# A change to a kernel

A Trainium2 kernel in raw Bass. Each change is traced through the code before it is run; then its result is given, and at the end why.

## The inputs

The reference program's inputs, by name, type and shape:

~~~text
x: float32 [8, 512, 320]
ctx_2048: float32 [8, 1601, 512]
fside_Bx4x4_0: float32 [8, 4, 4]
L0_xattn_w_q: float32 [320, 320]
L0_xattn_w_k: float32 [512, 320]
L0_xattn_w_v: float32 [512, 320]
L0_xattn_w_k_ip: float32 [512, 320]
L0_xattn_w_v_ip: float32 [512, 320]
L0_xattn_w_out: float32 [320, 320]
L0_xattn_b_out: float32 [320]
~~~

## The kernel

This version passes the check below. Parts that the changes do not touch are left out, as marked.

~~~python
import numpy as np
import concourse.bass as bass
from concourse import mybir
from contextlib import ExitStack
FP32 = mybir.dt.float32
F32R = mybir.dt.float32r
ALU = mybir.AluOpType
ACT = mybir.ActivationFunctionType
AX = mybir.AxisListType
B, S, D, C = 8, 512, 320, 512
HEADS, DH = 20, 16
TOKENS = 1601
IPT = 8
TEXT = TOKENS - IPT
KEYS = 1600
GH = 4
NG = HEADS // GH
GR = GH * DH
CT = C // 128
QT = S // 128
FULL = KEYS // 128
TAIL = KEYS - FULL * 128
TAILV = TEXT - FULL * 128
KT = FULL + 1
HALF = KEYS // 2
# ... lines 26 to 31 stand in the diff
SIDES = 2
SIDE = 128 // SIDES
HEADS_IN_TURN = (2, 0, 3, 1)
RING = 3
EXPS = FULL * GH + GH // 2
BLOCKS = (0, 0, 1)
# ... lines 38 to 40 left out
BANKS = 3
VISITS = FULL * GH // BANKS + 1
ROUNDS = VISITS
LEAD = 3
CHUNKS = FULL // 4
WIDE = 512
PAIRS = GH // SIDES * QT
# ... lines 48 to 50 left out
SCALE = float(DH) ** -0.5
# ... lines 52 to 54 left out
V_FIRST = 11
PV_AT = {0: FULL, 2: 0, 3: 1, 4: 2, 6: 3, 7: 4, 8: 5, 10: 6, 11: 7, 12: 8, 14: 9, 15: 10, 16: 11}
NEG_AT = 14
def work_plan(first, last):
    plan = {}
    def put(g, piece, total, *turns):
        at = 0
        for v, count in turns:
            assert (g, v) not in plan
            plan[g, v] = (piece, (at, at + count, total))
            at += count
        assert at == total
    put(0, ("Q", 2), 3, (0, 3))
    put(0, ("K", 3, 0), 4, (1, 3), (2, 1))
    put(0, ("K", 3, 1), 4, (3, 1), (4, 1), (5, 2))
    if not first:
        put(0, ("V", 9), 4, (6, 1), (7, 1), (8, 2))
# ... lines 72 to 78 stand in the diff
    if not first:
        put(1, ("OUT", 0), 4, (6, 2), (7, 2))
# ... lines 81 to 98 stand in the diff
        put(2, ("K", 5, 0), 4, (6, 1), (7, 1), (8, 2))
        put(2, ("V", 1), 4, (9, 3), (10, 1))
        put(2, ("K", 5, 1), 4, (11, 1), (12, 1), (13, 2))
        put(2, ("V", 2), 4, (15, 2), (16, 2))
        put(3, ("Q", 5), 3, (0, 3))
        put(3, ("V", 3), 4, (1, 3), (2, 1))
        put(3, ("K", 6, 0), 4, (3, 1), (4, 1), (5, 2))
# ... lines 106 to 119 stand in the diff
def ends(turn):
# ... lines 121 to 127 stand in the diff
        for v in range(VISITS):
            if v == NEG_AT and not (last and g == NG - 1):
                order["NEG", g + 1] = len(order)
            piece, turn = plan.get((g, v), (None, None))
            if begins(turn):
                order[piece] = len(order)
    return order
# ... lines 135 to 144 stand in the diff
PRO_ROUNDS = [(0, r) for r in range(1, ROUNDS)] + [(0, 0)] + [(1, r) for r in range(LEAD)]
SECOND_HALF = SIDES * CHUNKS * QT // BANKS + 1
PRO = [piece for piece, turn, _ in PRO_PLAN if begins(turn)]
PRO_ORDER = {p: n for n, p in enumerate(PRO)}
FIRST_WORK = len(work_order(True, False))
LOOP_WORK = len(work_order(False, False))
def tiles_at(v):
    return range(v * BANKS, min(EXPS, (v + 1) * BANKS))
def round_at(group_no, v):
    r = v + LEAD
    n = group_no + 1 + r // ROUNDS
    return (n, r % ROUNDS) if n < B * NG else (None, None)
def v_slot(b, t):
# ... lines 158 to 168 stand in the diff
            return ctx.enter_context(nc.sbuf_tensor(name, shape, dt))
        def sem(name):
            return ctx.enter_context(nc.semaphore(name))
        wq = sb("wq", [128, 3, D])
        wk = sb("wk", [128, CT, D])
# ... lines 174 to 180 stand in the diff
        box = sb("box", [128, B, 4, 4])
        inside = sb("inside", [128, B, QT, 4])
        cmp = sb("cmp", [128, B, QT, 4])
# ... lines 184 to 186 left out
        xt = sb("xt", [128, 3, S])
        xres = sb("xres", [128, QT, D])
        k_full = sb("k_full", [128, 2, CHUNK])
# ... lines 190 to 196 stand in the diff
        probs = sb("probs", [128, PROB_RING, GH, S])
        probs_tail = sb("probs_tail", [128, GH // 2, S])
        tile_max = sb("tile_max", [128, PAIRS, CHUNKS + 1, SIDES])
# ... lines 200 to 202 left out
        zero = sb("zero", [128, 1])
        o_sum = sb("o_sum", [128, S])
        sums = sb("sums", [128, GH * S // 128])
# ... lines 206 to 214 stand in the diff
        ip_max = sb("ip_max", [128, QT, HEADS])
        ip_sum = sb("ip_sum", [128, QT, HEADS])
        early = probs[:, :, :, :].rearrange("p a h n -> p (a h n)")
# ... lines 218 to 223 stand in the diff
        work_bank = ctx.enter_context(nc.psum_tensor("work_bank", [128, 512], FP32))
        weights_ip_loaded = sem("weights_ip_loaded")
        wv_ip_loaded = sem("wv_ip_loaded")
        head_loaded = sem("head_loaded")
        start_loaded = [sem(f"start_loaded{ct}") for ct in range(CT)]
# ... lines 229 to 235 left out
        consts_loaded = sem("consts_loaded")
# ... lines 237 to 243 left out
        stack_cleared = sem("stack_cleared")
# ... lines 245 to 251 left out
        stack_loaded = [sem(f"stack_loaded{slot}") for slot in range(RING)]
# ... lines 253 to 256 left out
        max_scores = sem("max_scores")
        max_taken = sem("max_taken")
        max_third_taken = sem("max_third_taken")
# ... lines 260 to 262 left out
        sums_loaded = sem("sums_loaded")
        recips_ready = sem("recips_ready")
        recips_stored = sem("recips_stored")
# ... lines 266 to 272 stand in the diff
        ip_exp_sum = sem("ip_exp_sum")
        work_full = sem("work_full")
        work_empty = sem("work_empty")
        out_stored = sem("out_stored")
        def work_number(b, piece, first, last):
            local = work_order(first, last)[piece]
            if first:
                return len(PRO) + local
            return b * LOOP_WORK + (len(PRO) + FIRST_WORK - LOOP_WORK + local)
# ... lines 282 to 298 left out
        def exact(ap):
            return ap.bitcast(F32R)
        def loads_of(n):
            return ((n // RING + 1) * LOADS - (0 if n % RING else LOADS - SIDES * len(BLOCKS))) * 16
        block = ctx.enter_context(nc.Block())
        @block.sync
        def _(sp):
# ... lines 306 to 310 left out
            def store_q(n):
                sp.wait_ge(q_step, n * 2 + 2)
                for half in range(2):
                    sp.dma_start(scratch_q[n % RING, :, :, half * QHALF:(half + 1) * QHALF].rearrange("a r n -> r a n"),
                                 q_parts[half * GR:(half + 1) * GR, :, :]).then_inc(q_stored, 16)
            def slot_free(n):
                if n >= RING:
                    sp.wait_ge(scores_ready, (n - RING + 1) * EXPS)
            def k_side(n, side):
                return scratch_k[n % RING].rearrange("a (i s c) n -> s a i c n", s=SIDES, c=GH // SIDES)[side]
            def load_k(n):
                sp.wait_ge(k_stored, (n + 1) * 32)
                slot = n % RING
# ... lines 324 to 330 stand in the diff
                    for block, part in enumerate(BLOCKS):
                        row = side * SIDE + block * DH
                        sp.dma_start(k_tail[row:row + DH, slot, :, side * TAIL:(side + 1) * TAIL],
                                     k_side(n, side)[part][:, :, FULL * 128:KEYS]).then_inc(tail_loaded[slot], 16)
            def load_first_k(c):
                sp.wait_ge(k_stored, 32)
# ... lines 337 to 344 stand in the diff
                for side in range(SIDES):
                    src = scratch_q[slot].rearrange("a (i s c) n -> s a i c n", s=SIDES, c=GH // SIDES)[side]
                    row = side * SIDE
# ... lines 348 to 350 left out
            def load_x(b):
                sp.dma_start(xt[:, 0:2, :], x_t[b, 0:256, :].rearrange("(c p) n -> p c n", p=128)).then_inc(x_loaded, 16)
                sp.dma_start(xt[0:64, 2, :], x_t[b, 256:D, :]).then_inc(x_loaded, 16)
            def pack(group_no, g, out_done):
# ... lines 355 to 357 left out
                for h in range(GH):
                    row = (g % 2) * GR + h * DH
# ... lines 360 to 363 left out
            def load_ctx_half(c):
                chunk = lambda a: a.rearrange("p (f c n) -> p f c n", f=2, c=2)[:, :, c, :]
                for ct in range(CT):
                    sp.dma_start(chunk(ctxt[:, ct, :]), chunk(ctx_t[0, ct * 128:(ct + 1) * 128, :]))\
                      .then_inc(ctx_loaded if c else start_loaded[ct], 16)
# ... lines 369 to 371 left out
            sp.dma_start(wq[:, 0:2, :], w_q[0:256, :].rearrange("(c p) n -> p c n", p=128)).then_inc(wq_loaded, 16)
            sp.dma_start(wq[0:64, 2, :], w_q[256:D, :]).then_inc(wq_loaded, 16)
# ... lines 374 to 387 stand in the diff
            sp.dma_start(wout[:, 0:2, :], w_out[0:256, :].rearrange("(c p) n -> p c n", p=128)).then_inc(wout_loaded, 16)
            sp.dma_start(wout[0:64, 2, :], w_out[256:D, :]).then_inc(wout_loaded, 16)
            sp.dma_start(wout[96:97, 2, :], b_out.unsqueeze(0)).then_inc(wout_loaded, 16)
            sp.wait_ge(wout_end_cleared, 1)
            for h in range(GH):
                row = (NG - 1) * GR + h * DH
                sp.dma_start(wout_end[h * 32:h * 32 + DH, :], w_out[row:row + DH, :]).then_inc(wout_end_loaded, 16)
# ... lines 395 to 423 left out
            end = len(PRO) + FIRST_WORK + (B - 2) * LOOP_WORK + len(work_order(False, True))
# ... lines 425 to 428 left out
        def _(pe):
            def strips(rows):
                return [(at, min(32, rows - at)) for at in range(0, rows, 32)]
            def k_piece(g, c, ct_range, place=work_bank):
# ... lines 433 to 442 left out
                if ct_range[-1] == CT - 1:
                    last.then_inc(work_full, 1)
            def q_piece(g, ct_range, place=work_bank):
                for ct in ct_range:
                    for half in range(2):
                        for at, rows in strips(GR):
                            dims = (g % NG) * GR + at
                            last = nc.tensor.matmul(place[half * GR + at:half * GR + at + rows, 0:QHALF],
                                                    wq[:, ct, dims:dims + rows], xt[:, ct, half * QHALF:(half + 1) * QHALF],
# ... lines 452 to 466 stand in the diff
                        for at, rows in strips(128):
                            key = t * 128 + at
                            last = nc.tensor.matmul(place[at:at + rows, 0:D], ctxt[:, ct, key:key + rows], wv[:, ct, :],
# ... lines 470 to 501 left out
            def spread_sums():
                for h in range(GH):
                    row = h * 32 + DH
# ... lines 505 to 507 left out
            def negative_piece(group_no):
                pe.wait_ge(neg_step, group_no * 3 + 3)
                nc.tensor.matmul(work_bank[0:NEGS, 0:128], neg_parts[:, :], ident_f[:, :], start=True, stop=True)\
                  .then_inc(work_full, 1)
            def work(b, piece, turn, first, last):
                number = lambda p: work_number(b, p, first, last)
                kind = piece[0]
                if begins(turn):
                    pe.wait_ge(work_empty, number(piece))
                if kind == "K":
                    k_piece(piece[1], piece[2], range(turn[0], turn[1]))
                elif kind == "Q":
# ... lines 520 to 527 stand in the diff
                    v_piece(piece[1], range(turn[0], turn[1]))
                elif kind == "OUT":
# ... lines 530 to 558 left out
                elif kind == "TB":
# ... lines 560 to 563 left out
                    last_mm.then_inc(work_full, 1)
            def begin_round(n, r):
                if n == 0 and r == 1:
                    pe.wait_ge(head_loaded, LOADS * 16)
                if r == (0 if n else SECOND_HALF):
                    pe.wait_ge(stack_loaded[n % RING], loads_of(n))
                if n == 0:
                    taken = r - 2 if r else ROUNDS - 1
                else:
# ... lines 573 to 578 stand in the diff
                    pe.wait_ge(max_third_taken, taken)
            def max_tile(n, r, k):
                i, slot = (r - 1) * BANKS + k, n % RING
                side, at, chunk = i % SIDES, i // (SIDES * CHUNKS), i // SIDES % CHUNKS
                c, t = at // QT, at % QT
                stack = slice(side * SIDE, side * SIDE + STACK)
                nc.tensor.matmul(round_place(n, r)[:, k, :], exact(q_stack[stack, slot, c, t * 128:(t + 1) * 128]),
                                 exact(k_stack[stack, slot, c, chunk * WIDE:(chunk + 1) * WIDE]),
# ... lines 587 to 600 stand in the diff
                if r == 0:
                    max_rest(n)
# ... lines 603 to 608 left out
            def exp_tile(n, at):
                slot, bank = n % RING, exp_place(n, at)
# ... lines 611 to 621 left out
                if at < FULL * GH:
                    kt, j = at // GH, at % GH
                    side, c = side_of(HEADS_IN_TURN[j])
                    stack = slice(side * SIDE, side * SIDE + ROWS)
# ... lines 626 to 631 left out
            def pv_tile(group_no, kt):
                b, g = group_no // NG, group_no % NG
                pe.wait_ge(probs_ready, group_no * EXPS + min(EXPS, (kt + 1) * GH))
                if kt == 0:
                    pe.wait_ge(o_read, group_no)
                for h in range(GH):
                    head = g * GH + h
                    p = probs[:, kt % PROB_RING, h, :] if kt < FULL else probs_tail[:, side_of(h)[1], :]
                    last = nc.tensor.matmul(pv_bank[h * 32:h * 32 + VW, :],
                                            v_ones[:, v_slot(b, kt), head * VW:(head + 1) * VW], p,
                                            start=(kt == 0), stop=(kt == FULL))
# ... lines 643 to 653 stand in the diff
                    for ct in range(CT):
                        last = nc.tensor.matmul(place[0:rows, m * 64:(m + 1) * 64],
                                                wv_ip[:, ct, m * 128:m * 128 + rows], ctx_ip[:, ct, :],
                                                start=(ct == 0), stop=(ct == CT - 1))
                last.then_inc(work_full, 1)
            rounds = iter(PRO_ROUNDS)
            for piece, turn, beside in PRO_PLAN:
                number = PRO_ORDER[piece]
                place = piece_place(number)
# ... lines 663 to 665 left out
                if piece[0] == "K":
                    if piece == ("K", 0, 1):
                        pe.wait_ge(ctx_loaded, CT * 16)
                    k_piece(piece[1], piece[2], range(turn[0], turn[1]), place)
                elif piece[0] == "Q":
                    pe.wait_ge(wq_loaded, 32)
                    pe.wait_ge(x_loaded, 32)
                    pe.wait_ge(cleared, 3)
                    q_piece(piece[1], range(turn[0], turn[1]), place)
# ... lines 675 to 682 stand in the diff
                elif piece[0] == "V":
                    pe.wait_ge(wv_loaded, 16)
# ... lines 685 to 691 stand in the diff
                    max_round(n, r)
                    if r:
# ... lines 694 to 738 left out
        def _(act):
            def copy(dst, src):
                return nc.scalar.activation(dst, src, ACT.Copy)
# ... lines 742 to 793 left out
            def o_copy(group_no):
                act.wait_ge(pv_done, (group_no + 1) * KT)
                act.wait_ge(o_packed, group_no * 64)
                copy(o_sum[:, :], pv_bank[:, :]).then_inc(o_read, 1)
            for ct in range(CT):
                act.dma_start(wk[:, ct, :], w_k[ct * 128:(ct + 1) * 128, :]).then_inc(start_loaded[ct], 16)
            for piece in PRO:
                number = PRO_ORDER[piece]
                place = piece_place(number)
                if piece[0] == "K":
                    k_copy(piece[1], piece[2], number, place)
                elif piece[0] == "Q":
# ... lines 806 to 823 stand in the diff
                    v_copy(0, piece[1], number, place)
                elif piece[0] == "NEG":
                    negative_copy(0, number, True)
            def body(b, first, last):
                plan = work_plan(first, last)
                for g in range(NG):
                    group_no = b * NG + g
                    for v in range(VISITS):
                        for at in exp_turn(group_no, v):
                            exp_tile(group_no, at)
                        if v == 0 and group_no:
# ... lines 835 to 841 stand in the diff
                        if not ends(turn):
                            continue
                        kind, number = piece[0], work_number(b, piece, first, last)
# ... lines 845 to 853 left out
                        elif kind == "WB":
                            act.wait_ge(work_full, number + 1)
                            copy(wout[0:64, 3, :], work_bank[0:64, 0:D])
                            copy(wout[64:96, 2, :], work_bank[64:96, 0:D]).then_inc(work_empty, 1)
                        elif kind == "TA":
                            act.wait_ge(work_full, number + 1)
                            copy(o_t[:, 3, :], work_bank[:, :]).then_inc(work_empty, 1)
                        elif kind == "TB":
                            act.wait_ge(work_full, number + 1)
                            copy(o_t[64:96, 2, :], work_bank[64:96, :]).then_inc(work_empty, 1)
            batches(body)
# ... lines 865 to 877 stand in the diff
                else:
# ... lines 879 to 886 stand in the diff
                at = i % (SIDES * CHUNKS)
                dve.wait_ge(max_scores, count - 1)
                nc.vector.reduce_max(flat[:, at:at + 2], place[:, 0:2, :], AX.X).then_inc(max_taken, 1)
                dve.wait_ge(max_scores, count)
                nc.vector.reduce_max(flat[:, at + 2:at + 3], place[:, 2, :], AX.X).then_inc(max_third_taken, 1)
            def negative_parts(group_no):
                parts = neg_parts[:, :].rearrange("p (s a m) -> p s a m", s=SIDES, a=PARTS)
                dve.wait_ge(max_taken, (group_no + 1) * ROUNDS)
                dve.wait_ge(max_third_taken, (group_no + 1) * (ROUNDS - 1))
# ... lines 896 to 898 left out
                nc.vector.tensor_copy(exact(parts[:, :, 0, :]), neg_max[:, :, :]).then_inc(neg_step, 1)
                dve.wait_ge(neg_step, group_no * 3 + 2)
                nc.vector.tensor_tensor(exact(parts[:, :, 1, :]), neg_max[:, :, :], parts[:, :, 0, :], ALU.subtract)\
                  .then_inc(neg_step, 1)
            def invert_sums(group_no):
# ... lines 904 to 914 stand in the diff
                    dve.wait_ge(ip_step, b * 5 + 1)
                    nc.vector.reduce_max(ip_max[:, :, :], scores, AX.X).then_inc(ip_step, 1)
                elif step == 2:
                    dve.wait_ge(ip_step, b * 5 + 2)
                    nc.vector.tensor_tensor(scores, scores, spread(ip_max), ALU.subtract).then_inc(ip_step, 1)
                elif step == 3:
                    dve.wait_ge(ip_exp, b + 1)
                    nc.vector.reduce_sum(ip_sum[:, :, :], scores, AX.X).then_inc(ip_exp_sum, 1)
                elif step == 4:
                    dve.wait_ge(ip_exp_sum, b + 1)
                    nc.vector.reciprocal(ip_max[:, :, :], ip_sum[:, :, :]).then_inc(ip_step, 1)
                else:
                    dve.wait_ge(ip_step, b * 5 + 4)
                    nc.vector.tensor_tensor(p_ip[:, :, :].rearrange("p q (h t) -> p q h t", t=IPT), scores, spread(ip_max), ALU.mult)\
                      .then_inc(ip_step, 1)
# ... lines 930 to 935 left out
            nc.vector.memset(zero[:, :], 0.0).then_inc(cleared, 1)
# ... lines 937 to 939 left out
            nc.vector.memset(q_stack[:, :, :, :], 0.0).then_inc(stack_cleared, 1)
            nc.vector.memset(k_tail[:, :, :, :], 0.0).then_inc(mask_step, 1)
            dve.wait_ge(mask_step, 1)
            for side in range(SIDES):
# ... lines 944 to 949 stand in the diff
            v = v_ones[:, V_RING, :].rearrange("p (g s c d) -> p g s c d", s=SIDES, c=GH // SIDES, d=VW)
            nc.vector.memset(v_ones[:, 0:V_RING, DH:HEADS * VW:VW], 1.0).then_inc(cleared, 1)
            for side in range(SIDES):
# ... lines 953 to 959 stand in the diff
                place = grid_sb[:, axis, :].unsqueeze(1).unsqueeze(3).to_broadcast([128, B, QT, 4])
                limit = box[:, :, :, corner].unsqueeze(2).to_broadcast([128, B, QT, 4])
                nc.vector.tensor_tensor((cmp if n else inside)[:, :, :, :], place, limit, op).then_inc(mask_step, 1)
                step += 1
                dve.wait_ge(mask_step, step)
# ... lines 965 to 983 left out
            def body(b, first, last):
                plan = work_plan(first, last)
                for g in range(NG):
                    group_no = b * NG + g
                    for v in range(VISITS):
                        n, r = round_at(group_no, v)
                        if n is not None:
# ... lines 991 to 1006 stand in the diff
            batches(body)
            end = len(PRO) + FIRST_WORK + (B - 2) * LOOP_WORK + len(work_order(False, True))
            dve.wait_ge(spread_done, 1)
            dve.wait_ge(o_scaled, B * NG - 1)
            def invert_end(t):
                cols = slice(t * 128, (t + 1) * 128)
                nc.vector.reciprocal(r_wide[:, cols], work_bank[:, cols]).then_inc(spread_inverted, 1)
# ... lines 1014 to 1025 left out
        def _(pool):
            def split_k(n, c, number):
# ... lines 1028 to 1030 left out
                part = k_parts[:, :, c * CHUNK:(c + 1) * CHUNK]
# ... lines 1032 to 1034 left out
                nc.gpsimd.tensor_tensor(exact(part[:, 1, :]), k_full[:, c, :], part[:, 0, :], ALU.subtract).then_inc(k_split, 1)
            def split_q(n, number):
                pool.wait_ge(work_empty, number + 1)
                pool.wait_ge(q_stored, n * 32)
                nc.gpsimd.tensor_tensor(exact(q_parts[:, 0, :]), q_full[:, :], zero[:, :].to_broadcast([128, QHALF]), ALU.add)\
# ... lines 1040 to 1050 stand in the diff
                                        own_v_sb[:, :].unsqueeze(1).unsqueeze(3).to_broadcast([128, 2, 8, IPT]), ALU.mult)
                nc.gpsimd.tensor_tensor(vip_own[0:64, 2, 0:GH, :], src[0:64, 2, :].unsqueeze(1).to_broadcast([64, GH, IPT]),
                                        own_v_sb[0:64, 0:GH].unsqueeze(2).to_broadcast([64, GH, IPT]), ALU.mult).then_inc(vip_ready, 1)
            def load_sums(group_no):
                pool.wait_ge(o_read, group_no + 1)
                pool.dma_start(sums[:, :], o_sum[DH:128:32, :]).then_inc(sums_loaded, 16)
# ... lines 1057 to 1061 left out
            def scale_o(group_no):
                pool.wait_ge(r_wide_loaded, (group_no + 1) * 16)
                nc.gpsimd.tensor_tensor(o_sum[:, :], o_sum[:, :], r_wide[:, :], ALU.mult).then_inc(o_scaled, 1)
            def load_ctx(b):
                n = (b - 1) * NG + NG // 2 + 1
                pool.wait_ge(stack_loaded[n % RING], loads_of(n))
                for c in range(CT):
                    pool.dma_start(ctxt[:, c, :], ctx_t[b, c * 128:(c + 1) * 128, :]).then_inc(ctx_next_loaded, 16)
# ... lines 1070 to 1076 stand in the diff
            pool.dma_start(box[:, :, :, :].rearrange("p b m k -> p (b m k)"),
                           boxes.rearrange("b m k -> (b m k)").partition_broadcast(128)).then_inc(consts_loaded, 16)
            nc.gpsimd.memset(k_stack[SIDE + SIDE // 2:128, :, :, :], 1.0).then_inc(stack_end_cleared, 1)
            pool.wait_ge(stack_end_cleared, 1)
            pool.wait_ge(cleared, 1)
            split_k(0, 0, PRO_ORDER["K", 0, 0])
            pool.dma_start(ctx_ip, ctx_ip_t.rearrange("(c p) n -> p c n", p=128)).then_inc(weights_ip_loaded, 16)
            pool.dma_start(wk_ip, w_k_ip.rearrange("(c p) n -> p c n", p=128)).then_inc(weights_ip_loaded, 16)
# ... lines 1085 to 1096 stand in the diff
                number = lambda piece: work_number(b, piece, first, last)
# ... lines 1098 to 1103 stand in the diff
                        if n == 1 and group_no:
                            spread_recips(group_no - 1)
# ... lines 1106 to 1116 left out
                        scale_o(group_no - 1)
                    if g == 1:
# ... lines 1119 to 1127 stand in the diff
    import concourse.bacc as bacc
    from concourse.bass_utils import run_bass_kernel_spmd
    x, ctx = np.asarray(x), np.asarray(ctx_2048)
# ... lines 1131 to 1135 left out
    rows = np.arange(128)[:, None]
# ... lines 1137 to 1139 left out
    arrays = {
        "x": x,
        "x_t": x.transpose(0, 2, 1),
        "ctx_t": text.transpose(0, 2, 1),
# ... lines 1144 to 1150 stand in the diff
        "w_k_ip": dims_first(L0_xattn_w_k_ip),
        "w_v_ip": L0_xattn_w_v_ip, "w_out": L0_xattn_w_out, "b_out": L0_xattn_b_out,
    }
# ... lines 1154 to 1163 left out
~~~

## The check

Each version is built for the chip and then run in the instruction-level simulator with its race detector on. The run must end, and the outputs must be finite and agree with the reference within bounds. A version can fail by a data race, a semaphore race, a deadlock, NaN or inf, wrong values, a read of memory that it has not written, or a refusal by the build. The simulator fills memory that was never written with NaN and refuses most reads of bytes that still belong to an earlier tile. The race detector takes semaphore waits and drains, with what follows from them, as order. Queue order serves between TensorE's matmuls and transposes, except in the row-tile case below; on another engine it does not order a compute instruction's write after an earlier compute instruction's read, whatever the distance. It also counts as data races, when nothing orders them, two engines on one PSUM bank and 32-partition quadrant, reads included; two matmuls from different row tiles of one tiling mode into one bank and quadrant; and two Pool instructions in which different Q7 cores both read or both write the same 16 partitions, the cores being counted from each operand's start partition. A wait on an engine's compute instruction covers its earlier compute instructions. Most reads of SBUF or PSUM bytes last written under another tensor's name are refused, padding included.

## Change 1, to the kernel above

~~~diff
--- before.py
+++ after.py
@@ -26,6 +26,10 @@
 CHUNK = HALF // 2
 QHALF = S // 2
 VW = DH + 1
+WITH_AGAIN = TEXT + 1
+REST = WITH_AGAIN - KEYS // 512 * 512
+WITH_IP = REST + IPT
+IN_BANK = 512 // WITH_IP
 PARTS = 2
 STACK = 3 * DH
 ROWS = STACK + PARTS
@@ -72,7 +76,6 @@
         put(0, ("V", 10), 4, (9, 3), (10, 1))
     put(0, ("V", 11), 4, (11, 2), (12, 2))
     put(0, ("V", 12), 4, (13, 4))
-    put(0, ("IP", 2), 1, (16, 1))
     put(1, ("Q", 3), 3, (0, 3))
     put(1, ("K", 4, 0), 4, (1, 3), (2, 1))
     put(1, ("K", 4, 1), 4, (3, 1), (4, 1), (5, 2))
@@ -81,18 +84,16 @@
         put(1, ("OUT", 1), 4, (8, 1), (9, 3))
         put(1, ("OUT", 2), 4, (10, 2), (11, 2))
         put(1, ("OUT", 3), 4, (12, 1), (13, 3))
-    put(1, ("IP", 3), 1, (16, 1))
     put(2, ("Q", 4), 3, (0, 3))
-    put(2, ("IP", 4), 1, (1, 1))
     put(2, ("WA",), 1, (2, 1))
     put(2, ("WB",), 1, (3, 1))
     if last:
-        put(3, ("TA",), 4, (12, 4))
-        put(3, ("TB",), 4, (13, 4))
+        put(4, ("TA",), 4, (6, 4))
+        put(4, ("TB",), 4, (7, 4))
         for t in range(QT):
             put(4, ("OUT_EARLY", t), 4, (8 + 2 * t, 2), (9 + 2 * t, 2))
     else:
-        put(3, ("TA",), 4, (16, 4))
+        put(4, ("TA",), 4, (15, 4))
         put(4, ("TB",), 4, (16, 4))
     if not last:
         put(2, ("V", 0), 4, (4, 1), (5, 3))
@@ -106,14 +107,12 @@
         put(3, ("V", 4), 4, (6, 1), (7, 1), (8, 2))
         put(3, ("K", 6, 1), 4, (9, 3), (10, 1))
         put(3, ("V", 5), 4, (11, 1), (12, 1), (13, 2))
-        put(3, ("IP", 5), 1, (14, 1))
         put(4, ("Q", 6), 3, (0, 3))
         put(4, ("V", 6), 4, (1, 3), (2, 1))
         put(4, ("K", 7, 0), 4, (3, 1), (4, 1), (5, 2))
         put(4, ("V", 7), 4, (6, 1), (7, 1), (8, 2))
         put(4, ("K", 7, 1), 4, (9, 3), (10, 1))
         put(4, ("V", 8), 4, (11, 1), (12, 1), (13, 2))
-        put(4, ("IP", 6), 1, (14, 1))
     return plan
 def begins(turn):
     return turn is not None and turn[0] == 0
@@ -121,7 +120,8 @@
     return turn is not None and turn[1] == turn[2]
 SPLITS = tuple((("Q", g + 2), ("K", g + 3, 0), ("K", g + 3, 1)) for g in range(NG))
 INVERT_AT = 4
-SOFTMAX_AT = (3, 5, 6, 9, 10, 11)
+SOFTMAX_AT = ((3, 15), (3, 16), (4, 0), (4, 3), (4, 4), (4, 5))
+IP_EXP_AT = (4, 1)
 def work_order(first, last):
     plan, order = work_plan(first, last), {}
     for g in range(NG):
@@ -135,10 +135,10 @@
 ALL = (0, 4, 4)
 HALVES = ((0, 2, 4), (2, 4, 4))
 PRO_PLAN = [(p, ALL, 0) for p in (("K", 0, 0), ("K", 1, 0), ("K", 0, 1))] + [(("Q", 0), (0, 3, 3), 0), (("K", 1, 1), ALL, 0)]
-PRO_PLAN += [(p, ALL, 0) for p in (("V", 0), ("V", 1), ("KIP",), ("V", 2), ("IP", 0))] + [(("Q", 1), (0, 3, 3), 0)]
+PRO_PLAN += [(p, ALL, 0) for p in (("V", 0), ("V", 1), ("KIP",), ("V", 2))] + [(("Q", 1), (0, 3, 3), 0)]
 TWO_PLACES = len(PRO_PLAN)
-PRO_PLAN += [(("VIP",), ALL, 1), (("IP", 1), ALL, 1)]
-PRO_PLAN += [(("V", t), half, 1) for t in range(3, V_FIRST - 1) for half in HALVES]
+PRO_PLAN += [(("VIP",), ALL, 1)]
+PRO_PLAN += [(("V", t), half, 1 + (t == 3 and half[0] == 0)) for t in range(3, V_FIRST - 1) for half in HALVES]
 PRO_PLAN += [(("V", V_FIRST - 1), HALVES[0], 1), (("V", V_FIRST - 1), HALVES[1], 0)]
 PRO_PLAN += [(("NEG", 0), ALL, 0)] + [(("K", 2, c), half, 1 - c * n) for c in range(2) for n, half in enumerate(HALVES)]
 assert sum(n for _, _, n in PRO_PLAN) == ROUNDS + LEAD
@@ -158,11 +158,12 @@
     return (b * FULL + t) % V_RING if t < FULL else V_RING
 def side_of(head):
     return head // 2, head % 2
-def cross_attention(nc, x, x_t, ctx_t, ctx_ip_t, boxes, grid, own_k_rows, own_v_rows, ident, w_q, w_k, w_v, w_k_ip, w_v_ip,
+def cross_attention(nc, x, x_t, ctx_t, ctx_ip_t, boxes, grid, own_v_rows, ident, w_q, w_k, w_v, w_k_ip, w_v_ip,
                     w_out, b_out, out):
     scratch_k = nc.dram_tensor("scratch_k", (RING, PARTS, GR, KEYS), FP32, kind="Internal").ap()
     scratch_q = nc.dram_tensor("scratch_q", (RING, PARTS, GR, S), FP32, kind="Internal").ap()
     scratch_r = nc.dram_tensor("scratch_r", (GH, S), FP32, kind="Internal").ap()
+    scratch_ip = nc.dram_tensor("scratch_ip", (PARTS, GR, NG * B * IPT), FP32, kind="Internal").ap()
     ctx = ExitStack()
     with ctx:
         def sb(name, shape, dt=FP32):
@@ -174,7 +175,6 @@
         wv = sb("wv", [128, CT, D])
         wout = sb("wout", [128, 4, D])
         wout_end = sb("wout_end", [128, D])
-        own_k_sb = sb("own_k_sb", [128, 8])
         own_v_sb = sb("own_v_sb", [128, 8])
         ident_f = sb("ident_f", [128, 128])
         grid_sb = sb("grid_sb", [128, 2, QT])
@@ -190,7 +190,8 @@
         k_parts = sb("k_parts", [128, PARTS, HALF])
         q_full = sb("q_full", [128, QHALF])
         q_parts = sb("q_parts", [128, PARTS, QHALF])
-        k_stack = sb("k_stack", [128, RING, GH // SIDES, KEYS])
+        k_stack = sb("k_stack", [128, RING, GH // SIDES, WITH_AGAIN + IPT])
+        ip_stack = sb("ip_stack", [128, GH // SIDES, NG, B * IPT])
         k_tail = sb("k_tail", [128, RING, GH // SIDES, SIDES * TAIL])
         q_stack = sb("q_stack", [128, RING, GH // SIDES, S])
         v_ones = sb("v_ones", [128, V_RING + 1, HEADS * VW])
@@ -206,9 +207,7 @@
         recips = sb("recips", [128, GH * S // 128])
         r_wide = sb("r_wide", [128, S])
         o_t = sb("o_t", [128, 4, S])
-        kip = sb("kip", [128, NG, B * IPT])
         vip = sb("vip", [128, 3, B * IPT])
-        kip_own = sb("kip_own", [128, NG, 8, IPT])
         vip_own = sb("vip_own", [128, 3, 8, IPT])
         s_ip = sb("s_ip", [128, QT, HEADS * IPT])
         p_ip = sb("p_ip", [128, QT, HEADS * IPT])
@@ -218,6 +217,9 @@
         wk_ip = early[:, 0:CT * D].rearrange("p (c n) -> p c n", c=CT)
         wv_ip = early[:, CT * D:2 * CT * D].rearrange("p (c n) -> p c n", c=CT)
         ctx_ip = early[:, 2 * CT * D:2 * CT * D + CT * B * IPT].rearrange("p (c n) -> p c n", c=CT)
+        at_kip = 2 * CT * D + CT * B * IPT
+        kip = early[0:GR, at_kip:at_kip + NG * B * IPT]
+        kip_parts = early[0:GR, at_kip + NG * B * IPT:at_kip + (1 + PARTS) * NG * B * IPT].rearrange("p (a n) -> p a n", a=PARTS)
         exp_bank = ctx.enter_context(nc.psum_tensor("exp_bank", [128, BANKS, 512], FP32))
         max_bank = ctx.enter_context(nc.psum_tensor("max_bank", [128, BANKS, 512], FP32))
         pv_bank = ctx.enter_context(nc.psum_tensor("pv_bank", [128, 512], FP32))
@@ -266,7 +268,10 @@
         r_wide_loaded = sem("r_wide_loaded")
         o_scaled = sem("o_scaled")
         o_packed = sem("o_packed")
-        kip_ready = sem("kip_ready")
+        kip_split = sem("kip_split")
+        kip_stored = sem("kip_stored")
+        ip_stack_loaded = sem("ip_stack_loaded")
+        ip_placed = sem("ip_placed")
         vip_ready = sem("vip_ready")
         ip_step = sem("ip_step")
         ip_exp = sem("ip_exp")
@@ -324,7 +329,8 @@
                 for side in range(SIDES):
                     for block, part in enumerate(BLOCKS):
                         row = side * SIDE + block * DH
-                        sp.dma_start(k_stack[row:row + DH, slot, :, :], k_side(n, side)[part]).then_inc(stack_loaded[slot], 16)
+                        sp.dma_start(k_stack[row:row + DH, slot, :, 0:WITH_AGAIN], k_side(n, side)[part][:, :, 0:WITH_AGAIN])\
+                          .then_inc(stack_loaded[slot], 16)
             def load_tail(n):
                 slot = n % RING
                 for side in range(SIDES):
@@ -337,8 +343,18 @@
                 for side in range(SIDES):
                     for block, part in enumerate(BLOCKS):
                         row = side * SIDE + block * DH
-                        sp.dma_start(k_stack[row:row + DH, 0, c, :], k_side(0, side)[part][:, c, :])\
+                        sp.dma_start(k_stack[row:row + DH, 0, c, 0:WITH_AGAIN], k_side(0, side)[part][:, c, 0:WITH_AGAIN])\
                           .then_inc(stack_loaded[0] if c else head_loaded, 16)
+            def store_ip():
+                sp.wait_ge(kip_split, 2)
+                sp.dma_start(scratch_ip.rearrange("a r n -> r a n"), kip_parts).then_inc(kip_stored, 16)
+            def load_ip():
+                sp.wait_ge(kip_stored, 16)
+                for side in range(SIDES):
+                    src = scratch_ip.rearrange("a (i s c) n -> s a i c n", s=SIDES, c=GH // SIDES)[side]
+                    for block, part in enumerate(BLOCKS):
+                        row = side * SIDE + block * DH
+                        sp.dma_start(ip_stack[row:row + DH, :, :, :].rearrange("p c g n -> p c (g n)"), src[part]).then_inc(ip_stack_loaded, 16)
             def load_q(n, loaded):
                 sp.wait_ge(q_stored, (n + 1) * 32)
                 slot = n % RING
@@ -374,14 +390,16 @@
             sp.dma_start(wv[:, :, :], w_v.rearrange("(c p) n -> p c n", p=128)).then_inc(wv_loaded, 16)
             store_k(0)
             store_q(0)
-            sp.wait_ge(stack_cleared, 4)
+            sp.wait_ge(stack_cleared, 5)
             sp.wait_ge(stack_end_cleared, 1)
             load_first_k(0)
             load_q(0, head_loaded)
             load_first_k(1)
             load_tail(0)
+            store_ip()
             store_k(1)
             store_q(1)
+            load_ip()
             load_k(1)
             load_q(1, stack_loaded[1])
             load_tail(1)
@@ -452,15 +470,6 @@
                                                     start=(ct == 0), stop=(ct == 2))
                 if ct_range[-1] == 2:
                     last.then_inc(work_full, 1)
-            def ip_piece(g, q_number, kip_count, place=work_bank):
-                pe.wait_ge(work_empty, q_number + 1)
-                pe.wait_ge(kip_ready, kip_count)
-                for n in range(2):
-                    for at, rows in strips(128):
-                        last = nc.tensor.matmul(place[at:at + rows, n * 64:(n + 1) * 64],
-                                                q_full[:, n * 128 + at:n * 128 + at + rows],
-                                                kip_own[:, g % NG, :, :].rearrange("p h t -> p (h t)"), start=True, stop=True)
-                last.then_inc(work_full, 1)
             def v_piece(t, ct_range, place=work_bank):
                 for ct in ct_range:
                     if t < FULL:
@@ -520,8 +529,6 @@
                     if piece[1] == 5 and begins(turn):
                         pe.wait_ge(x_next_loaded, (b + 1) * 32)
                     q_piece(piece[1], range(turn[0], turn[1]))
-                elif kind == "IP":
-                    ip_piece(piece[1], number(("Q", piece[1])), b + (2 if piece[1] >= NG else 1))
                 elif kind == "V":
                     if piece[1] == 0 and begins(turn):
                         pe.wait_ge(ctx_next_loaded, (b + 1) * CT * 16)
@@ -573,6 +580,8 @@
                     taken = n * ROUNDS + r
                 if taken > 0:
                     pe.wait_ge(max_taken, taken)
+                if r == 0:
+                    pe.wait_ge(max_third_taken, max(n, 1) * (ROUNDS - 1))
             def begin_third(n, r):
                 taken = n * (ROUNDS - 1) + r - 1 if n else r - 2
                 if taken > 0:
@@ -587,14 +596,17 @@
                                  start=True, stop=True).then_inc(max_scores, 1)
             def max_rest(n):
                 slot = n % RING
-                for at in range(PAIRS):
-                    c, t = at // QT, at % QT
+                pe.wait_ge(ip_placed, n + 1)
+                for turn in range(PAIRS):
                     for side in range(SIDES):
+                        at = turn if side else (turn - 1) % PAIRS
+                        c, t = at // QT, at % QT
+                        bank, col = (side, at) if at < IN_BANK else (SIDES, side)
                         stack = slice(side * SIDE, side * SIDE + STACK)
-                        mm = nc.tensor.matmul(max_bank[:, side, at * TAIL:(at + 1) * TAIL],
+                        mm = nc.tensor.matmul(max_bank[:, bank, col * WITH_IP:(col + 1) * WITH_IP],
                                               exact(q_stack[stack, slot, c, t * 128:(t + 1) * 128]),
-                                              exact(k_stack[stack, slot, c, CHUNKS * WIDE:KEYS]), start=True, stop=True)
-                        if at == PAIRS - 1:
+                                              exact(k_stack[stack, slot, c, CHUNKS * WIDE:CHUNKS * WIDE + WITH_IP]), start=True, stop=True)
+                        if turn == PAIRS - 1:
                             mm.then_inc(max_scores, 1)
             def max_round(n, r):
                 begin_round(n, r)
@@ -643,11 +655,9 @@
                 last.then_inc(pv_done, 1)
             def ip_keys(place):
                 for g in range(NG):
-                    for half in range(2):
-                        for ct in range(CT):
-                            last = nc.tensor.matmul(place[half * GR:(half + 1) * GR, g * 64:(g + 1) * 64],
-                                                    wk_ip[:, ct, g * GR:(g + 1) * GR], ctx_ip[:, ct, :],
-                                                    start=(ct == 0), stop=(ct == CT - 1))
+                    for ct in range(CT):
+                        last = nc.tensor.matmul(place[0:GR, g * 64:(g + 1) * 64], wk_ip[:, ct, g * GR:(g + 1) * GR], ctx_ip[:, ct, :],
+                                                start=(ct == 0), stop=(ct == CT - 1))
                 last.then_inc(work_full, 1)
             def ip_values(place):
                 for m, rows in enumerate((128, 128, 64)):
@@ -675,8 +685,6 @@
                 elif piece[0] == "KIP":
                     pe.wait_ge(weights_ip_loaded, 32)
                     ip_keys(place)
-                elif piece[0] == "IP":
-                    ip_piece(piece[1], PRO_ORDER["Q", piece[1]], 1, place)
                 elif piece[0] == "VIP":
                     pe.wait_ge(wv_ip_loaded, 16)
                     ip_values(place)
@@ -685,7 +693,7 @@
                     v_piece(piece[1], range(turn[0], turn[1]), place)
                 else:
                     pe.wait_ge(cleared, 9)
-                    pe.wait_ge(consts_loaded, 80)
+                    pe.wait_ge(consts_loaded, 64)
                     negative_piece(0)
                 for _ in range(beside):
                     n, r = next(rounds)
@@ -806,18 +814,11 @@
                     q_copy(piece[1], number, place)
                 elif piece[0] == "KIP":
                     act.wait_ge(work_full, number + 1)
-                    copy(kip[:, :, :].rearrange("p g n -> p (g n)"), place[:, 0:D]).then_inc(work_empty, 1)
+                    copy(kip, place[0:GR, 0:D]).then_inc(work_empty, 1)
                 elif piece[0] == "VIP":
                     act.wait_ge(work_full, number + 1)
                     copy(vip[:, 0:2, :].rearrange("p m n -> p (m n)"), place[:, 0:128])
                     copy(vip[0:64, 2, :], place[0:64, 128:192]).then_inc(work_empty, 1)
-                elif piece[0] == "IP":
-                    act.wait_ge(work_full, number + 1)
-                    src = place[:, 0:128].rearrange("p (n f m) -> p n f m", n=2, f=2)
-                    for half in range(2):
-                        last = nc.scalar.activation(s_ip[:, half * 2:half * 2 + 2, piece[1] * 32:(piece[1] + 1) * 32], src[:, :, half, :],
-                                                    ACT.Copy, scale=SCALE)
-                    last.then_inc(work_empty, 1)
                 elif piece[0] == "V":
                     if piece[1] == 0:
                         act.wait_ge(cleared, 9)
@@ -835,7 +836,7 @@
                             o_copy(group_no - 1)
                         if v == NEG_AT and group_no + 1 < B * NG:
                             negative_copy(group_no + 1, work_number(b, ("NEG", g + 1), first, last), False)
-                        if (g, v) == (2, 8):
+                        if (g, v) == IP_EXP_AT:
                             act.wait_ge(ip_step, b * 5 + 3)
                             nc.scalar.activation(s_ip[:, :, :], s_ip[:, :, :], ACT.Exp).then_inc(ip_exp, 1)
                         piece, turn = plan.get((g, v), (None, None))
@@ -865,13 +866,6 @@
             o_copy(B * NG - 1)
         @block.vector
         def _(dve):
-            def ip_scale(g, number):
-                dve.wait_ge(work_full, number + 1)
-                src = work_bank[:, 0:128].rearrange("p (n f m) -> p n f m", n=2, f=2)
-                for half in range(2):
-                    last = nc.vector.tensor_scalar(
-                        s_ip[:, half * 2:half * 2 + 2, (g % NG) * 32:(g % NG + 1) * 32], src[:, :, half, :], SCALE, None, ALU.mult)
-                last.then_inc(work_empty, 1)
             def take_max(n, r):
                 if n == 0:
                     count = r * BANKS if r else EXPS
@@ -879,8 +873,15 @@
                     count = n * EXPS + SIDES + r * BANKS
                 if r == 0:
                     dve.wait_ge(max_scores, count)
-                    nc.vector.reduce_max(tile_max[:, :, CHUNKS, :].rearrange("p q s -> p s q"),
-                                         max_bank[:, 0:SIDES, :].rearrange("p s (q k) -> p s q k", k=TAIL), AX.X).then_inc(max_taken, 1)
+                    head = max_bank[:, 0:SIDES, 0:IN_BANK * WITH_IP].rearrange("p s (q k) -> p s q k", k=WITH_IP)
+                    end = max_bank[:, SIDES, 0:SIDES * WITH_IP].rearrange("p (s k) -> p s k", k=WITH_IP)
+                    nc.vector.reduce_max(tile_max[:, 0:IN_BANK, CHUNKS, :].rearrange("p q s -> p s q"), head[:, :, :, 0:REST], AX.X)
+                    nc.vector.reduce_max(tile_max[:, IN_BANK, CHUNKS, :], end[:, :, 0:REST], AX.X)
+                    g = n % NG
+                    to = s_ip[:, :, g * GH * IPT:(g + 1) * GH * IPT].rearrange("p t (s c k) -> p c s t k", s=SIDES, c=GH // SIDES)
+                    nc.vector.tensor_scalar(to[:, 0, :, :, :], head[:, :, 0:QT, REST:WITH_IP], SCALE, None, ALU.mult)
+                    nc.vector.tensor_scalar(to[:, 1, :, 0:QT - 1, :], head[:, :, QT:IN_BANK, REST:WITH_IP], SCALE, None, ALU.mult)
+                    nc.vector.tensor_scalar(to[:, 1, :, QT - 1, :], end[:, :, REST:WITH_IP], SCALE, None, ALU.mult).then_inc(max_taken, 1)
                     return
                 i, place = (r - 1) * BANKS, round_place(n, r)
                 flat = tile_max[:, i // (SIDES * CHUNKS), :, :].rearrange("p k s -> p (k s)")
@@ -904,11 +905,11 @@
                 dve.wait_ge(sums_loaded, (group_no + 1) * 16)
                 dve.wait_ge(recips_stored, group_no * 16)
                 nc.vector.reciprocal(recips[:, :], sums[:, :]).then_inc(recips_ready, 1)
-            def ip_softmax(b, step, number):
+            def ip_softmax(b, step):
                 scores = s_ip[:, :, :].rearrange("p q (h t) -> p q h t", t=IPT)
                 spread = lambda a: a[:, :, :].unsqueeze(3).to_broadcast([128, QT, HEADS, IPT])
                 if step == 0:
-                    dve.wait_ge(work_empty, number + 1)
+                    dve.wait_ge(max_taken, (b * NG + NG - 1) * ROUNDS + 1)
                     m = mask[:, b, :, :].unsqueeze(2).to_broadcast([128, QT, HEADS, IPT])
                     nc.vector.tensor_tensor(scores, scores, m, ALU.add).then_inc(ip_step, 1)
                 elif step == 1:
@@ -944,6 +945,7 @@
                 rows = slice(side * SIDE + SIDE // 2, (side + 1) * SIDE)
                 nc.vector.memset(k_tail[rows, :, :, side * TAIL:(side + 1) * TAIL], 1.0).then_inc(stack_cleared, 1)
             nc.vector.memset(k_stack[SIDE // 2:SIDE, :, :, :], 1.0).then_inc(stack_cleared, 1)
+            nc.vector.memset(ip_stack[:, :, :, :], 0.0).then_inc(stack_cleared, 1)
             nc.vector.memset(pv_bank[:, :], 0.0).then_inc(cleared, 1)
             nc.vector.memset(v_ones[:, V_RING, :], 0.0).then_inc(mask_step, 1)
             dve.wait_ge(mask_step, 2)
@@ -953,7 +955,7 @@
                 nc.vector.memset(v[side * TAIL:side * TAIL + TAILV, :, side, :, DH], 1.0).then_inc(cleared, 1)
             nc.vector.memset(o_t[96:97, 2, :], 1.0).then_inc(cleared, 1)
             nc.vector.memset(neg_parts[:, :], 0.0).then_inc(cleared, 1)
-            dve.wait_ge(consts_loaded, 80)
+            dve.wait_ge(consts_loaded, 64)
             tests = ((0, 0, ALU.is_ge), (1, 1, ALU.is_ge), (0, 2, ALU.is_le), (1, 3, ALU.is_le))
             step = 2
             for n, (axis, corner, op) in enumerate(tests):
@@ -991,16 +993,14 @@
                             take_max(n, r)
                             if r == ROUNDS - 1:
                                 negative_parts(n)
-                        if g == 2 and v in SOFTMAX_AT:
-                            ip_softmax(b, SOFTMAX_AT.index(v), work_number(b, ("IP", 4), first, last))
+                        if (g, v) in SOFTMAX_AT:
+                            ip_softmax(b, SOFTMAX_AT.index((g, v)))
                         if v == INVERT_AT and group_no:
                             invert_sums(group_no - 1)
                         piece, turn = plan.get((g, v), (None, None))
                         if ends(turn):
                             number = work_number(b, piece, first, last)
-                            if piece[0] == "IP":
-                                ip_scale(piece[1], number)
-                            elif piece[0] == "OUT":
+                            if piece[0] == "OUT":
                                 out_add(b, piece[1], number, work_bank[:, 0:D])
                             elif piece[0] == "OUT_EARLY":
                                 out_add(B, piece[1], number, work_bank[:, 0:D])
@@ -1040,11 +1040,20 @@
                   .then_inc(q_step, 1)
                 pool.wait_ge(q_step, n * 2 + 1)
                 nc.gpsimd.tensor_tensor(exact(q_parts[:, 1, :]), q_full[:, :], q_parts[:, 0, :], ALU.subtract).then_inc(q_step, 1)
-            def own_k(b):
-                src = kip[:, :, b * IPT:(b + 1) * IPT].unsqueeze(2).to_broadcast([128, NG, 8, IPT])
-                nc.gpsimd.tensor_tensor(kip_own[:, :, :, :], src,
-                                        own_k_sb[:, :].unsqueeze(1).unsqueeze(3).to_broadcast([128, NG, 8, IPT]), ALU.mult)\
-                  .then_inc(kip_ready, 1)
+            def split_kip():
+                pool.wait_ge(work_empty, PRO_ORDER["KIP",] + 1)
+                nc.gpsimd.tensor_tensor(exact(kip_parts[:, 0, :]), kip, zero[0:GR, :].to_broadcast([GR, NG * B * IPT]), ALU.add)\
+                  .then_inc(kip_split, 1)
+                pool.wait_ge(kip_split, 1)
+                nc.gpsimd.tensor_tensor(exact(kip_parts[:, 1, :]), kip, kip_parts[:, 0, :], ALU.subtract).then_inc(kip_split, 1)
+            def place_ip(n):
+                if n > RING:
+                    pool.wait_ge(max_taken, (n - RING) * ROUNDS + 1)
+                elif n == RING:
+                    pool.wait_ge(max_taken, ROUNDS)
+                b, g = n // NG, n % NG
+                nc.gpsimd.tensor_tensor(exact(k_stack[:, n % RING, :, WITH_AGAIN:WITH_AGAIN + IPT]), ip_stack[:, :, g, b * IPT:(b + 1) * IPT],
+                                        zero[:, :].unsqueeze(1).to_broadcast([128, GH // SIDES, IPT]), ALU.add).then_inc(ip_placed, 1)
             def own_v(b):
                 src = vip[:, :, b * IPT:(b + 1) * IPT]
                 nc.gpsimd.tensor_tensor(vip_own[:, 0:2, :, :], src[:, 0:2, :].unsqueeze(2).to_broadcast([128, 2, 8, IPT]),
@@ -1070,7 +1079,6 @@
             def load_x(b):
                 pool.dma_start(xt[:, 0:2, :], x_t[b, 0:256, :].rearrange("(c p) n -> p c n", p=128)).then_inc(x_next_loaded, 16)
                 pool.dma_start(xt[0:64, 2, :], x_t[b, 256:D, :]).then_inc(x_next_loaded, 16)
-            pool.dma_start(own_k_sb[:, :], own_k_rows).then_inc(consts_loaded, 16)
             pool.dma_start(own_v_sb[:, :], own_v_rows).then_inc(consts_loaded, 16)
             pool.dma_start(ident_f[:, :], ident).then_inc(consts_loaded, 16)
             pool.dma_start(grid_sb[:, :, :], grid).then_inc(consts_loaded, 16)
@@ -1085,12 +1093,14 @@
             split_k(0, 1, PRO_ORDER["K", 0, 1])
             split_q(0, PRO_ORDER["Q", 0])
             pool.dma_start(wv_ip, w_v_ip.rearrange("(c p) n -> p c n", p=128)).then_inc(wv_ip_loaded, 16)
-            pool.wait_ge(consts_loaded, 80)
-            pool.wait_ge(work_empty, PRO_ORDER["KIP",] + 1)
-            own_k(0)
+            pool.wait_ge(consts_loaded, 64)
+            split_kip()
             for c in range(2):
                 split_k(1, c, PRO_ORDER["K", 1, c])
             split_q(1, PRO_ORDER["Q", 1])
+            pool.wait_ge(ip_stack_loaded, SIDES * len(BLOCKS) * 16)
+            for n in range(2):
+                place_ip(n)
             for c in range(2):
                 split_k(2, c, PRO_ORDER["K", 2, c])
             def body(b, first, last):
@@ -1098,6 +1108,8 @@
                 for g in range(NG):
                     group_no = b * NG + g
                     splits = [p for p in SPLITS[g] if not (last and p[1] > 4)]
+                    if group_no + 2 < B * NG:
+                        place_ip(group_no + 2)
                     if group_no:
                         load_sums(group_no - 1)
                     for n, piece in enumerate(splits):
@@ -1119,9 +1131,6 @@
                         own_v(b)
                         if not last:
                             load_ctx(b + 1)
-                    if g == 2 and not last:
-                        pool.wait_ge(work_full, number(("IP", 4)) + 1)
-                        own_k(b + 1)
             batches(body)
 def kernel(x, ctx_2048, fside_Bx4x4_0, L0_xattn_w_q, L0_xattn_w_k, L0_xattn_w_v, L0_xattn_w_k_ip, L0_xattn_w_v_ip,
            L0_xattn_w_out, L0_xattn_b_out):
@@ -1144,7 +1153,6 @@
         "ctx_ip_t": ctx[:, TEXT:].transpose(2, 0, 1).reshape(C, B * IPT),
         "boxes": np.asarray(fside_Bx4x4_0),
         "grid": places.reshape(2, QT, 128).transpose(2, 0, 1),
-        "own_k_rows": (rows // GR * GH + rows % GH == np.arange(8)[None, :]).astype(np.float32),
         "own_v_rows": (rows // DH == np.arange(8)[None, :]).astype(np.float32),
         "ident": np.eye(128, dtype=np.float32),
         "w_q": dims_first(L0_xattn_w_q), "w_k": dims_first(L0_xattn_w_k), "w_v": L0_xattn_w_v,
~~~

### Trace

**Step 1. The hunks in order.**
- Constants: `WITH_AGAIN`=1594, `REST`=58, `WITH_IP`=66, `IN_BANK`=7.
- `work_plan`: the IP pieces go; TA moves to (4,15), or (4,6) with TB at (4,7) in the last batch.
- `SOFTMAX_AT` becomes (3,15),(3,16),(4,0),(4,3),(4,4),(4,5), and the exponential sits at (4,1).
- `PRO_PLAN`: IP 0 and IP 1 go, and V 3 takes two rounds.
- Buffers: `own_k_sb`, `kip_own` and the old `kip` go; `ip_stack` and `scratch_ip` arrive; `k_stack` is 1602 wide; `kip` and `kip_parts` live inside `probs`.
- Semaphores: `kip_split`, `kip_stored`, `ip_stack_loaded`, `ip_placed` replace `kip_ready`.
- SP: narrower K loads, `store_ip`, `load_ip`, and `stack_cleared` 5.
- PE: `ip_piece` goes, `begin_round` gains a wait, `max_rest` uses three banks, `ip_keys` writes 64 rows.
- ACT: the KIP copy shrinks. DVE: `take_max(n, 0)` also writes `s_ip`; the softmax moves; one memset is added. Pool: `split_kip` and `place_ip`. `consts_loaded` falls to 64.

**Step 2. Prologue counts.** The sum of `beside` is 1 (VIP) + 15 (V 3 to V 9) + 1 + 3 = 20 = `ROUNDS + LEAD`. `stack_cleared` gets q_stack 1, k_tail 2, k_stack 1, ip_stack 1 = 5. One constants DMA is gone, so 80 becomes 64. `piece_place` is left out, so its use of the smaller `TWO_PLACES` cannot be checked.

**Step 3. Space and aliasing.** SBUF changes by +48 +2560 −32 −1280 −1280 = +16 bytes per partition; the total cannot be formed. `kip` starts at element 2816 of `early` and `kip_parts` ends at 3776. The old views needed 2816, so `PROB_RING` is at least 2, giving 4096 elements. Can an exponential overwrite `kip_parts` before `store_ip` reads it? `load_ip` waits `kip_stored` 16, `place_ip(0)` waits `ip_stack_loaded` 96, `max_rest(0)` waits `ip_placed` 1, and NEG 0 follows `max_taken` 17. The first exponentials need that negative maximum, so the chain orders them.

**Step 4. `ip_stack` and `place_ip`.** The DVE memset of all partitions precedes SP's DMAs through `stack_cleared` 5. The DMAs fill rows 0–47 and 64–111 with 2×320 elements; source order `i c n` matches. Pool then reads written bytes only. Columns 1594–1601 are disjoint from the K loads at 0:1594. Slot reuse: n=3 waits `max_taken` 17, since (0,0) is the 17th round; n=4 waits 1·17+1=18, the rest of group 1; n=39 waits 36·17+1. Each is the completion of the rest round that read the slot. All of `place_ip`'s operands start at partition 0.

**Step 5. Deadlock.** SP runs `store_ip`, `store_k(1)`, `store_q(1)`, `load_ip`; Pool runs `split_kip`, the group 1 splits, then waits `ip_stack_loaded`. Neither waits on a later step of the other. PE reaches (0,0) after V 10's first half and (1,0) after the first half of K 2,0, while `place_ip(1)` precedes `split_k(2)`. No cycle appears.

**Step 6. Banks in `max_rest`.** Side 0 takes `at` 7,0,…,6; side 1 takes 0,…,7. Pair 7 goes to bank 2: side 0 at turn 0, columns 0–65; side 1 at turn 7, columns 66–131. These are two row tiles in one bank with no wait between. Are they in flight together? Thirteen or more matmuls lie between them, and the Trainium skill (TensorE: Matmul & The Clock Gate) says matmuls start and end in program order, but its PSUM page leaves keeping row tiles apart to software. A detector that ignores distance would call this a race. It stays open as a possible fault.

**Step 7. Bank 2 against DVE.** Before the rest round, `pe.wait_ge(max_third_taken, max(n, 1) * (ROUNDS - 1))` gives 16, 16, 32. Round 1 then waits `max_taken` n·17+1, carried by the last of the five DVE instructions, so their reads are covered.

**Step 8. Shapes in `take_max(n, 0)`.** `head` is [128,2,7,66] and `end` is [128,2,66]. Outputs are [2,7] and [2] maxima, then [2,4,8], [2,3,8] and [2,8] scores. Pair 7 is c=1, t=3, matching `QT - 1`. Each instruction has one PSUM input and writes SBUF.

**Step 9. When is each `s_ip` slice written?** `round_at(group_no, v)` uses r=v+3 and n=group_no+1+r//17. At v=14, r=17, so `take_max(group_no + 2, 0)` runs.
- Groups 0 and 1 are taken in the prologue.
- (b=0, g=0, v=14): n=2, columns 64:96.
- (0,1,14): n=3, columns 96:128.
- (0,2,14): n=4, columns 128:160. Batch 0 is now complete.
- (0,3,14): n=5, g=5%5=0, columns 0:32, holding batch 1's scores, since `place_ip(5)` used b=1.

**Step 10. When does the softmax read?** Step 0 is at (3,15) and reads all 160 columns. Its wait is `(b * NG + NG - 1) * ROUNDS + 1` = 69, the end of group 4's rest, long past. The group 5 write stood one visit earlier in DVE's stream. There is one `s_ip` with no batch dimension. So the softmax of batch 0 uses batch 1's scores for heads 0–3 with batch 0's mask and values. A middle batch, b=3: n=20 is taken at (3,14) of batch 3 and again overwrites columns 0:32. In b=7, n would be 40 and `round_at` gives None.

**Step 11. Is this also a race?** At (3,15) `take_max(5, 1)` waits on scores that PE issued only after `max_taken` 86, which covers the overwrite. The order is fixed, and it is the wrong one. Group 6's write at (4,14) follows step 5 at (4,5) through the same max handshakes. The values stay finite.

**Step 12. Remaining places.** TA at (4,6) in the last batch follows step 5 at (4,5); no two pieces share a visit. The wait inside the removed `own_k` block served only `kip_own`.

**Step 13. Weighing.** The overwritten scores of heads 0–3 in batches 0 to 6 are certain on every schedule and should give values outside the bounds. The row-tile pair in bank 2 is the rival: it would be met first if the detector gives no credit for distance between matmuls. The forecast is wrong values.

Verdict before the run: it gives wrong values (chance of passing: 5 in 100).

### Result

The version failed with a data race.

~~~text
PsumBankConflict: PSUM bank conflict (core 0): PE WRITE(max_bank) and the earlier PE WRITE(max_bank) both use PSUM bank 5, partitions 0-31, and nothing orders them: the earlier instruction is PE instruction #337 and engine PE is only synchronized with PE instructions through #328. PSUM collision: two Tensor Engine matmuls from different row tiles (stationary operands at SBUF partitions 0 and 64, tiling mode 64x128) write the same PSUM bank quadrant (partitions 0-127 and 0-127) without ordering. The PE array runs different row tiles of one tiling mode concurrently; on trn2 this is NRT error 1004 (PSUM_COLLISION) at 4 or more fp32 columns per matmul and silently wrong sums at 1-2 columns.
Prior Instruction I-1869 :  PE Matmult wait:S[ip_placed]>=1 out=[dt.float32@max_bank_set+1024:[[1536, 128], [1, 66]]] in=[dt.float32r@k_stack_set+3138:[[9612, 48], [1, 66]], dt.float32r@q_stack_set+896:[[3072, 48], [1, 128]]] start_tensor_calc=True stop_tensor_calc=True tile_size=(64, 128) tile_position=(0, 0) 
Current Instruction I-1884 :  PE Matmult out=[dt.float32@max_bank_set+1090:[[1536, 128], [1, 66]]] in=[dt.float32r@k_stack_set+618306:[[9612, 48], [1, 66]], dt.float32r@q_stack_set+197504:[[3072, 48], [1, 128]]] start_tensor_calc=True stop_tensor_calc=True tile_size=(64, 128) tile_position=(64, 0)  update:S[max_scores]++1
~~~

## Trying a fix

Step 6: I-1869 is side 0's pair 7 (row tile 0, `max_bank` column 1024), I-1884 side 1's (row tile 64, column 1090), both bank 5. Sixteen 66-column outputs need a third bank, so PE must wait between them. Step 10's overwritten `s_ip` needs the softmax one group earlier.

~~~diff
--- before.py
+++ after.py
@@ -121,6 +121,6 @@
 SPLITS = tuple((("Q", g + 2), ("K", g + 3, 0), ("K", g + 3, 1)) for g in range(NG))
 INVERT_AT = 4
-SOFTMAX_AT = ((3, 15), (3, 16), (4, 0), (4, 3), (4, 4), (4, 5))
-IP_EXP_AT = (4, 1)
+SOFTMAX_AT = ((2, 15), (2, 16), (3, 0), (3, 3), (3, 4), (3, 5))
+IP_EXP_AT = (3, 1)
 def work_order(first, last):
     plan, order = work_plan(first, last), {}
@@ -273,4 +273,5 @@
         ip_stack_loaded = sem("ip_stack_loaded")
         ip_placed = sem("ip_placed")
+        end_written = sem("end_written")
         vip_ready = sem("vip_ready")
         ip_step = sem("ip_step")
@@ -603,8 +604,12 @@
                         c, t = at // QT, at % QT
                         bank, col = (side, at) if at < IN_BANK else (SIDES, side)
+                        if side and at >= IN_BANK:
+                            pe.wait_ge(end_written, n + 1)
                         stack = slice(side * SIDE, side * SIDE + STACK)
                         mm = nc.tensor.matmul(max_bank[:, bank, col * WITH_IP:(col + 1) * WITH_IP],
                                               exact(q_stack[stack, slot, c, t * 128:(t + 1) * 128]),
                                               exact(k_stack[stack, slot, c, CHUNKS * WIDE:CHUNKS * WIDE + WITH_IP]), start=True, stop=True)
+                        if not side and at >= IN_BANK:
+                            mm.then_inc(end_written, 1)
                         if turn == PAIRS - 1:
                             mm.then_inc(max_scores, 1)
~~~

Side 0's matmul at turn 0 raises `end_written`; side 1's at turn 7 waits for it, once per group. The softmax now runs from (2,15), after group 4's scores at (2,14), to (3,5), before the overwrite at (3,14), with the max handshakes ordering reads before that write. The left-out waits of TA and TB and the code never reached by the failed run remain the risk; a pass is likely. Chance of passing: 80 in 100.

The patched version passed the check.

The pass shows that the two edits together are enough for the check; no run had shown the `s_ip` fault by itself. The patched version was not run on a chip. Neither edit was tested alone, so the softmax move rests on the code. It is also not the only cure: a second `s_ip` buffer would serve, if space allowed.

## Why change 1 failed

The check counts queue order between TensorE's matmuls except across row tiles of one tiling mode in one bank and quadrant, and the Trainium skill's PSUM page leaves it to software to keep different row tiles from accessing one bank at the same time. Before the change `max_bank[:, side, ...]` gave each side its own bank.

Collisions between row tiles are measured on trn2. Whether these two still overlap after fourteen matmuls was not run; matmuls also end in program order, so harm here is unclear.

The trace in hindsight. Step 6 found the exact pair and then left it open: "A detector that ignores distance would call this a race." Step 13 ranked it as a rival only. The check states the exception for row tiles, and the printed loop has no wait after `pe.wait_ge(ip_placed, n + 1)`, so the report was certain. It also comes in the prologue, before any output could be compared. "Thirteen or more" is exactly fourteen. Step 1's "V 3 takes two rounds" is wrong: its first half takes two and its second half one, three in all, as step 2's sum has it.

The second fault, of steps 9 to 11, holds by the code, but the failed run stopped before it.

To carry over. When a change packs matmul outputs more tightly into PSUM, list for each bank the start partitions of the stationary operands that write it. Writes from two different row tiles of one tiling mode into one bank and quadrant need an order that rests on a semaphore wait or a drain, directly or through other waits, however many matmuls separate them.
